# A change to a kernel

A Trainium2 kernel in raw Bass. Each change is traced through the code before it is run; then its result is given, and at the end why.

## The inputs

From the reference program:

~~~python
kernel_name = 'mk_sandwich_d1_jaxref_r8_f3b1ac'
~~~

The reference program's inputs, by name, type and shape:

~~~text
L0_attn_hidden_states: float32 [2, 512, 512]
L0_attn_in_proj_w: float32 [10304, 512]
L0_attn_conv_weight: float32 [6144, 4]
L0_attn_conv_bias: float32 [6144]
L0_attn_dt_bias: float32 [64]
L0_attn_A_log: float32 [64]
L0_attn_D: float32 [64]
L0_attn_norm_weight: float32 [4096]
L0_attn_out_proj_w: float32 [512, 4096]
L0_ffn_gate_q: int32 [1792, 512]
L0_ffn_gate_s: float32 [1792, 4]
L0_ffn_up_q: int32 [1792, 512]
L0_ffn_up_s: float32 [1792, 4]
L0_ffn_down_q: int32 [512, 1792]
L0_ffn_down_s: float32 [512, 14]
~~~

## The kernel

This version passes the check below. Parts that the changes do not touch are left out, as marked.

~~~python
from contextlib import ExitStack
import concourse.bass as bass
from concourse import mybir
F32 = mybir.dt.float32
F32R = mybir.dt.float32r
I32 = mybir.dt.int32
ALU = mybir.AluOpType
ACT = mybir.ActivationFunctionType
P = 128
DM = 512
NB, L = 2, 512
T = NB * L
NH, HD, NS = 64, 64, 128
NG = 8
HG = NH // NG
Q = 128
NC = L // Q
NT = T // Q
KT = DM // P
GW = HG * HD
CT = GW // P
NTILE = 2 + 2 * CT
NCONV = 2 + CT
TAPS = 4
NPAR = NCONV * (TAPS + 1) + 2 * CT
PD, PNW = NCONV * (TAPS + 1), NCONV * (TAPS + 1) + CT
# ... lines 27 to 29 left out
NU = NB * NG
DT, WE, CUM, DEC = range(4)
TILES = [(True, 0), (True, 1), (True, 2), (False, 0), (True, 3), (True, 4), (True, 5), (False, 1), (False, 2), (False, 3)]
# ... lines 33 to 38 left out
def tiles_in_part(p, rounds):
    return [r - p for r in rounds if 0 <= r - p < NT]
def tiles_up_to(n, conv):
    return sum(k == conv for k, _ in TILES[:n])
def last_user(n, same):
# ... lines 44 to 51 stand in the diff
        def sb(name, shape, dt, scope=ctx):
            return scope.enter_context(nc.sbuf_tensor(name, shape, dt))
        xT_hi = sb("xT_hi", [P, KT, T], F32R)
        xT_lo = sb("xT_lo", [P, KT, T], F32R)
        oacc = sb("oacc", [P, NT, DM], F32)
        con = sb("con", [P, 4, P], F32)
# ... lines 58 to 63 left out
        ident, tri, mask4, ones = (con[:, i, :] for i in range(4))
        mix = ExitStack()
        wo_raw = sb("wo_raw", [P, CT, DM], F32, mix)
        w_hi = sb("w_hi", [P, NTILE, KT, P], F32R, mix)
        w_lo = sb("w_lo", [P, NTILE, KT, P], F32R, mix)
        wo_hi = sb("wo_hi", [P, CT, DM], F32R, mix)
        wo_lo = sb("wo_lo", [P, CT, DM], F32R, mix)
        w_raw = sb("w_raw", [P, 2, KT * P], F32, mix)
        xc = sb("xc", [P, NB, NCONV, L], F32, mix)
        gate = sb("gate", [P, NB, CT, L], F32, mix)
        acc = sb("acc", [P, 2, L], F32, mix)
        th = sb("th", [P, L], F32, mix)
        cumb = sb("cumb", [P, 2, HG, Q], F32, mix)
        ecum = sb("ecum", [P, 2, CT, Q], F32, mix)
# ... lines 78 to 81 left out
        ybuf = sb("ybuf", [P, CT, Q], F32, mix)
        ysq = sb("ysq", [P, CT * Q], F32, mix)
        zbuf = sb("zbuf", [P, CT, Q], F32, mix)
        z_hi = sb("z_hi", [P, CT, Q], F32R, mix)
        z_lo = sb("z_lo", [P, CT, Q], F32R, mix)
        hst = sb("hst", [P, HG, HD], F32, mix)
        hdec = sb("hdec", [P, HG, HD], F32, mix)
        tab = sb("tab", [P, NU, 4, NC, HG], F32, mix)
        cur = sb("cur", [P, NB, 4, NC, HG], F32, mix)
        par = sb("par", [P, NG, NPAR], F32, mix)
        cpar = sb("cpar", [P, NB, NPAR], F32, mix)
        hp = sb("hp", [NH, 4], F32, mix)
# ... lines 94 to 96 left out
        xin = sb("xin", [P, 4, DM], F32, ffn)
        f_q = sb("f_q", [P, 2 * DM], I32, ffn)
        f_s = sb("f_s", [P, 2 * DM], F32, ffn)
        f_hi = sb("f_hi", [P, 2, 2 * DM], F32R, ffn)
        f_lo = sb("f_lo", [P, 2, 2 * DM], F32R, ffn)
        f_th = sb("f_th", [P, 2 * NB, L], F32, ffn)
        h_hi = sb("h_hi", [P, FT, T], F32R, ffn)
        h_lo = sb("h_lo", [P, FT, T], F32R, ffn)
        ffn.close()
        bank = [ctx.enter_context(nc.psum_tensor(f"bank{i}", [P, DM], F32)) for i in range(8)]
        B_OP, B_XT, B_S, B_YD, B_YO = bank[3:8]
# ... lines 108 to 113 stand in the diff
        s_scr = sem("s_scr")
        stats, aggr, var_eps, rstd = (sem(n) for n in ("stats", "aggr", "var_eps", "rstd"))
        const_set = sem("const_set")
        normed, xtp, xt_hi_done, xt_lo_done = (sem(n) for n in ("normed", "xtp", "xt_hi_done", "xt_lo_done"))
        wdt_split, dt_mm, pre_pe, pre_act, pre_dve = (
            sem(n) for n in ("wdt_split", "dt_mm", "pre_pe", "pre_act", "pre_dve"))
        ip_done, tap0, taps, th_done, xc_done = (sem(n) for n in ("ip_done", "tap0", "taps", "th_done", "xc_done"))
        tap_step, pre_step = sem("tap_step"), sem("pre_step")
        w_hi_done, w_lo_done, wo_hi_done, wo_lo_done = (
            sem(n) for n in ("w_hi_done", "w_lo_done", "wo_hi_done", "wo_lo_done"))
        cpar_done, cur_done = sem("cpar_done"), sem("cur_done")
        st_done, xt_done, yd_done, yo_done, dh_done, ssq_done, op_done = (
            sem(n) for n in ("st_done", "xt_done", "yd_done", "yo_done", "dh_done", "ssq_done", "op_done"))
        diff_done, e_done, sq_done, z_hi_done = sem("diff_done"), sem("e_done"), sem("sq_done"), sem("z_hi_done")
        sm_done, bt_done, xdt_done, m_done, yl_done, t1_done, y_done, h_done, z_lo_done = (
            sem(n) for n in ("sm_done", "bt_done", "xdt_done", "m_done", "yl_done", "t1_done", "y_done",
                             "h_done", "z_lo_done"))
        ms_done, oacc_done = sem("ms_done"), sem("oacc_done")
        dx_done, xw_done, hd_done, z_done, ysum_half, ysum, r_done = (
            sem(n) for n in ("dx_done", "xw_done", "hd_done", "z_done", "ysum_half", "ysum", "r_done"))
        s_xin = [sem(f"s_xin{i}") for i in range(4)]
        ln1, x2_done, x2n_done, x2tp = (sem(n) for n in ("ln1", "x2_done", "x2n_done", "x2tp"))
# ... lines 136 to 142 left out
        def wait(eng, s, n):
            if not isinstance(n, int) or n > 0:
                eng.wait_ge(s, n)
# ... lines 146 to 163 left out
        def steps(g):
            for b in range(NB):
                for c in range(NC):
                    more = not (b == NB - 1 and last_group(g))
                    yield b, c, g * NB + b, (g * NB + b) * NC + c, more, (g + b), 1 - b
        def wait_tile_read(eng, n, u):
            if TILES[n][0]:
                wait(eng, taps, u * NCONV + tiles_up_to(n + 1, True))
            else:
                wait(eng, xc_done, u * NTILE + n + 1)
# ... lines 174 to 180 left out
            else:
                eng.wait_ge(y_done, u * (NC - 1) + c)
        cumf = cumb[:].rearrange("p s h i -> p (s h i)")
        dt_raw, dt_abs = cumf[0:NH, 0:T], cumf[0:NH, T:2 * T]
        dt_e1 = ecum[:].rearrange("p s k i -> p (s k i)")[0:NH, :]
# ... lines 186 to 200 stand in the diff
                wait(sp, w_hi_done, g * NTILE + n - 1)
                wait(sp, w_lo_done, g * NTILE + n - 1)
                sp.dma_start(w_raw[:, n % 2, :], win[g, :, n, :]).then_inc(s_raw[n % 2], 16)
# ... lines 204 to 240 stand in the diff
                            if SPLIT_AT[n] == st + 1:
                                load_w(g + 1, n)
                        if st == 1:
                            load_wo(g + 1)
                    elif st == 1:
                        sp.wait_ge(wo_lo_done, NG * CT)
                        for t in range(4):
                            load_x(t)
                    elif st == NC:
                        sp.wait_ge(ip_done, NU * NTILE)
                        load_f(0)
            def load_x(t):
                wait(sp, x2tp, t - 3)
                sp.dma_start(xin[:, t % 4, :], x[t * P:(t + 1) * P, :]).then_inc(s_xin[t % 4], 16)
            def load_f(i):
                wait(sp, f_lo_done, i)
                sp.dma_start(f_q[:], gu_q[i]).then_inc(s_fq, 16)
                sp.dma_start(f_s[:], gu_s[i].unsqueeze(0).broadcast_to([P, 2 * DM])).then_inc(s_fs, 16)
            def load_down(i):
                wait(sp, f_lo_done, FT + max(i - 1, 0))
                w = half(i)
                sp.dma_start(f_q[:, w], dn_q[i]).then_inc(s_down[i % 2], 16)
                sp.dma_start(f_s[:, w], dn_s[i].unsqueeze(0).broadcast_to([P, DM])).then_inc(s_down[i % 2], 16)
            groups(sp, body)
            for t in range(4, NT):
                load_x(t)
            with sp.Fori(1, FT) as i:
                load_f(i)
            for i in range(FT):
                load_down(i)
            for t in range(NT):
                sp.wait_ge(y_out[t % 2], t // 2 + 1)
                sp.dma_start(out[t * P:(t + 1) * P, :], oacc[:, t, :]).then_inc(s_out, 16)
# ... lines 274 to 298 stand in the diff
                wait(pe, w_lo_done, g * NTILE + n + 1)
                m, back = last_user(n, BANKS)
                wait_tile_read(pe, m, u - back)
                s = slice(b * L, (b + 1) * L)
                for k in range(KT):
# ... lines 304 to 326 stand in the diff
                pe.wait_ge(ysum, q + 1)
                wait(pe, oacc_done, q)
                nc.tensor.matmul(B_OP[:, 0:1], ysq[:, 0:Q], ones[:, 0:1], start=True, stop=True).then_inc(ssq_done, 1)
            def out_project(g, q, changes):
                pe.wait_ge(z_hi_done, q + 1)
                pe.wait_ge(z_lo_done, q + 1)
                pe.wait_ge(wo_hi_done, (g + 1) * CT)
                pe.wait_ge(wo_lo_done, (g + 1) * CT)
                pe.wait_ge(h_done, changes)
                for k in range(CT):
                    last = split_product(B_OP[:], z_hi[:, k, :], z_lo[:, k, :], wo_hi[:, k, :], wo_lo[:, k, :],
                                         k == 0, k == CT - 1)
                last.then_inc(op_done, 1)
            def by_token(b, c, u, q):
                s = slice(c * Q, (c + 1) * Q)
                pe.wait_ge(xc_done, u * NTILE + ALL_CONV)
                wait(pe, sm_done, q)
                wait(pe, bt_done, q)
                nc.tensor.matmul(B_S[:, 0:Q], xc[:, b, 0, s], xc[:, b, 1, s], start=True, stop=True)
                nc.tensor.transpose(B_S[:, Q:2 * Q], xc[:, b, 0, s], ident).then_inc(st_done, 1)
                wait(pe, xdt_done, q)
                if more_x2 := tiles_in_part(3, [c + NC - 3] if isinstance(u, int) and u == NU - 1 else []):
                    pe.wait_ge(xt_lo_done, NT + more_x2[0] + 1)
                for k in range(CT):
                    last = nc.tensor.transpose(B_XT[:, k * P:(k + 1) * P], xc[:, b, 2 + k, s], ident)
                last.then_inc(xt_done, 1)
            by_token(0, 0, 0, 0)
            def body(g):
                for b, c, u, q, more, gn, bn in steps(g):
                    first = isinstance(q, int) and q == 0
# ... lines 357 to 361 left out
                    for h in range(HG):
                        last = nc.tensor.matmul(B_YD[(h % 2) * HD:(h % 2 + 1) * HD, (h // 2) * Q:(h // 2 + 1) * Q],
# ... lines 364 to 366 left out
                    if c > 0:
                        pe.wait_ge(h_done, nd)
                        wait(pe, t1_done, nd - 1)
                        for k in range(CT):
                            last = nc.tensor.matmul(B_YO[:, k * Q:(k + 1) * Q],
# ... lines 372 to 393 left out
            def transpose_x2(t, steps_used):
# ... lines 395 to 399 left out
                for k in range(KT):
                    last = nc.tensor.transpose(x2_bank(t)[:, k * P:(k + 1) * P], xin[:, t % 4, k * P:(k + 1) * P],
# ... lines 402 to 408 left out
            def pair(j):
                for r in range(2):
# ... lines 411 to 413 left out
                    for b in range(NB):
# ... lines 415 to 420 left out
                        for m, s_mm in ((0, g_mm), (1, u_mm)):
                            for k in range(KT):
                                w = slice(m * DM + k * P, m * DM + (k + 1) * P)
                                last = split_product(bank[4 * r + 2 * b + m][:], f_hi[:, r, w], f_lo[:, r, w],
# ... lines 425 to 431 left out
            def wait_down(i):
                pe.wait_ge(h_hi_done, (i + 1) * NB)
                pe.wait_ge(h_lo_done, (i + 1) * NB)
                pe.wait_ge(f_hi_done, FT + i + 1)
                pe.wait_ge(f_lo_done, FT + i + 1)
            for i in range(FT - 2):
                wait_down(i)
                for t in range(NT):
                    if i == 0 and t % 2 == 0:
                        pe.wait_ge(hbuf_done, (FT - 1) * NB + max(t // 2 - 1, 0))
                    last = down(i, t)
                last.then_inc(dn_mm, 1)
# ... lines 444 to 446 left out
                down(FT - 2, t)
                down(FT - 1, t).then_inc(dn_mm, 1)
        @block.scalar
        def _(act):
# ... lines 451 to 474 stand in the diff
                if conv:
                    act.wait_ge(cpar_done, u + 1)
                    m, back = last_user(n, ACC_SLOTS)
                    wait(act, xc_done, (u - back) * NTILE + m + 1)
                    p0 = k * (TAPS + 1)
                    nc.scalar.activation(acc[:, k % 2, :], bank[BANKS[n]][:], ACT.Identity,
                                         scale=cpar[:, b, p0 + TAPS - 1:p0 + TAPS], bias=cpar[:, b, p0 + TAPS:p0 + TAPS + 1]
                                         ).then_inc(tap0, 1)
                else:
                    wait(act, xc_done, u * NTILE + n)
                    nc.scalar.activation(th[:], bank[BANKS[n]][:], ACT.Tanh, scale=0.5).then_inc(th_done, 1)
            def second_pass(n, u):
                if TILES[n][0]:
# ... lines 488 to 510 stand in the diff
                for h in range(HG):
                    last = nc.scalar.activation(cumb[:, c % 2, h, :], cumb[:, c % 2, h, :], ACT.Relu, scale=-1.0,
                                                bias=cur[:, b, CUM, c, h:h + 1])
                last.then_inc(diff_done, 1)
                act.wait_ge(diff_done, q + 1)
                nc.scalar.activation(cumb[:, c % 2, :, :], cumb[:, c % 2, :, :], ACT.Exp, scale=-1.0).then_inc(e_done, 1)
            act.wait_ge(wdt_split, 2)
            act.wait_ge(dt_mm, NB)
            decays(0, 0, 0, 0)
            def body(g):
                for b, c, u, q, more, gn, bn in steps(g):
                    if nxt := following(b, c, u, more):
                        decays(*nxt, q + 1)
                    slot(SLOTS[c][0] if more else [], bn, u + 1)
                    wait_y(act, u, q, c)
                    wait(act, ssq_done, q)
                    nc.scalar.activation(ysq[:], ybuf[:].rearrange("p k i -> p (k i)"), ACT.Square).then_inc(sq_done, 1)
                    if not last_group(g):
                        for n in range(NTILE):
# ... lines 530 to 538 left out
                    if b == 0 and c == 0:
# ... lines 540 to 542 left out
                        for k in range(CT):
                            nc.scalar.activation(wo_hi[:, k, :], wo_raw[:, k, :], ACT.Copy,
                                                 scale=cpar[:, b, PNW + k:PNW + k + 1]).then_inc(wo_hi_done, 1)
# ... lines 546 to 565 left out
            def pair(j):
                for r in range(2):
# ... lines 568 to 572 left out
                    for b in range(NB):
                        act.wait_ge(g_mm, i * NB + b + 1)
                        wait(act, g_silu, (i - 1) * NB + b + 1)
                        nc.scalar.activation(f_th[:, b, :], bank[4 * r + 2 * b][:], ACT.Tanh, scale=0.5).then_inc(g_th, 1)
                    for b in range(NB):
                        act.wait_ge(hbuf_done, i * NB + b + 1)
                        nc.scalar.activation(h_hi[:, i, b * L:(b + 1) * L], f_th[:, 2 + b, :], ACT.Copy
# ... lines 580 to 583 left out
            for t in range(NT):
                act.wait_ge(shift_done, t + 1)
                wait(act, y_out[t % 2], t // 2)
                nc.scalar.activation(f_th[:, t % 2, :], bank[t][:], ACT.Identity, scale=ln_rs[:, 3 * NT + t:3 * NT + t + 1],
                                     bias=ln_sh[:, t:t + 1]).then_inc(fin_n, 1)
        @block.gpsimd
        def _(pool):
            nc.gpsimd.memset(mhalf[:], -0.5).then_inc(const_set, 1)
            pool.wait_ge(const_set, 1)
            def power(k):
                pool.wait_ge(var_eps, k + 1)
# ... lines 595 to 607 stand in the diff
                return cur[:, b, table, c, :].unsqueeze(2).broadcast_to([P, HG, HD])
            def skip_term(b, c, u, q):
                pool.wait_ge(xc_done, u * NTILE + ALL_CONV)
                pool.wait_ge(cpar_done, u + 1)
                wait(pool, sq_done, q)
                wait(pool, z_done, q)
                nc.gpsimd.tensor_tensor(ybuf[:], xc[:, b, 2:2 + CT, c * Q:(c + 1) * Q],
                                        cpar[:, b, PD:PD + CT].unsqueeze(2).broadcast_to([P, CT, Q]), ALU.mult
                                        ).then_inc(dx_done, 1)
            def state_terms(b, c, u, q):
                nd = u * (NC - 1) + c
                pool.wait_ge(cur_done, u + 1)
                if c < NC - 1:
                    pool.wait_ge(xdt_done, q + 1)
                    wait(pool, dh_done, nd)
                    nc.gpsimd.tensor_tensor(xw[:], xdt[:], over(WE, b, c), ALU.mult).then_inc(xw_done, 1)
                    if c > 0:
                        pool.wait_ge(h_done, nd)
                        nc.gpsimd.tensor_tensor(hdec[:], hst[:], over(DEC, b, c), ALU.mult).then_inc(hd_done, 1)
# ... lines 627 to 679 left out
            with pool.Fori(0, FT // 2 - 1) as j:
                for r in range(2):
                    split_f(j * 2 + r + 1, 1 - r, slice(0, 2 * DM))
            split_f(FT - 1, 1, slice(0, 2 * DM))
# ... lines 684 to 690 left out
        def _(dve):
            def moments(k, src):
                nc.vector.bn_stats(ln_st[:, k, :], src).then_inc(stats, 1)
                dve.wait_ge(stats, k + 1)
                nc.vector.bn_aggr(ln_mv[:, k, :], ln_st[:, k, :]).then_inc(aggr, 1)
                dve.wait_ge(aggr, k + 1)
                nc.vector.tensor_scalar(ln_ve[:, k:k + 1], ln_mv[:, k, 1:2], EPS, None, ALU.add).then_inc(var_eps, 1)
# ... lines 698 to 709 stand in the diff
                    dve.wait_ge(dx_done, q0)
                    dve.wait_ge(e_done, q0)
                    dve.wait_ge(xw_done, (u - 1) * (NC - 1))
                    dve.wait_ge(hd_done, (u - 1) * (NC - 2))
                    if b == 0:
                        dve.wait_ge(wo_hi_done, g * CT)
                if not (isinstance(u, int) and u == 0):
# ... lines 717 to 727 stand in the diff
                    done = u * NCONV + tiles_up_to(n, True)
                    dve.wait_ge(tap0, done + 1)
                    dve.wait_ge(cpar_done, u + 1)
                    p0 = k * (TAPS + 1)
                    for d in range(1, TAPS):
                        last = nc.vector.scalar_tensor_tensor(
                            out=acc[:, k % 2, d:L], in0=bank[BANKS[n]][:, 0:L - d],
                            scalar=cpar[:, b, p0 + TAPS - 1 - d:p0 + TAPS - d], in1=acc[:, k % 2, d:L],
                            op0=ALU.mult, op1=ALU.add)
                        if d < TAPS - 1:
                            last.then_inc(tap_step, 1)
                            dve.wait_ge(tap_step, done * (TAPS - 2) + d)
                    last.then_inc(taps, 1)
                else:
                    dve.wait_ge(th_done, u * NTILE + n + 1)
                    wait(dve, z_done, (u - 1) * NC)
                    nc.vector.scalar_tensor_tensor(out=gate[:, b, k, :], in0=th[:], scalar=1.0,
                                                   in1=bank[BANKS[n]][:], op0=ALU.add, op1=ALU.mult).then_inc(xc_done, 1)
            def second_use(n, b, u):
                conv, k = TILES[n]
                if conv:
                    dve.wait_ge(th_done, u * NTILE + n + 1)
                    wait(dve, dx_done, (u - 1) * NC)
                    wait(dve, yd_done, (u - 1) * NC)
                    wait(dve, yo_done, (u - 1) * (NC - 1))
                    nc.vector.scalar_tensor_tensor(out=xc[:, b, k, :], in0=th[:], scalar=1.0, in1=acc[:, k % 2, :],
                                                   op0=ALU.add, op1=ALU.mult).then_inc(xc_done, 1)
            def slot(tiles, b, u, before_last=None):
                for n in tiles:
                    if n > 0:
                        second_use(n - 1, b, u)
                    if before_last and n == tiles[-1]:
                        before_last()
                    first_use(n, b, u)
            dve.wait_ge(s_par, 16)
            nc.vector.tensor_scalar(par[:, :, PD:PD + 2 * CT], par[:, :, PD:PD + 2 * CT], 0.5, None, ALU.mult
                                    ).then_inc(pre_dve, 1)
            dve.wait_ge(pre_dve, 1)
            nc.vector.tensor_copy(cpar[:, 0, :], par[:, 0, :]).then_inc(cpar_done, 1)
# ... lines 767 to 782 stand in the diff
            nc.vector.tensor_scalar(hp[:, 3:4], hp[:, 2:3], -1.0, None, ALU.mult).then_inc(pre_dve, 1)
            dve.wait_ge(pre_step, 3)
            dve.wait_ge(pre_dve, 4)
            nc.vector.scalar_tensor_tensor(out=dt_h, in0=dt_raw, scalar=0.0, in1=dt_ln, op0=ALU.max, op1=ALU.add
                                           ).then_inc(pre_dve, 1)
            dve.wait_ge(pre_dve, 5)
            nc.vector.tensor_scalar(a_h, dt_h, hp[:, 3:4], None, ALU.mult).then_inc(pre_dve, 1)
            def by_unit(table, b):
# ... lines 791 to 823 stand in the diff
            slot(range(5, NTILE), 0, 0)
            dve.wait_ge(pre_step, 4)
            def mean_square(q):
                dve.wait_ge(ssq_done, q + 1)
                wait(dve, r_done, q)
                nc.vector.tensor_scalar(rms[:, 0:1], B_OP[:, 0:1], 1.0 / GW, EPS, ALU.mult, ALU.add
                                        ).then_inc(ms_done, 1)
            def gather_out(g, t, q):
                dve.wait_ge(op_done, q + 1)
                dve.wait_ge(r_done, q + 1)
                if isinstance(g, int) and g == 0:
                    nc.vector.tensor_scalar(oacc[:, t, :], B_OP[:], rms[:, 1:2], None, ALU.mult).then_inc(oacc_done, 1)
                else:
                    nc.vector.scalar_tensor_tensor(out=oacc[:, t, :], in0=B_OP[:], scalar=rms[:, 1:2], in1=oacc[:, t, :],
                                                   op0=ALU.mult, op1=ALU.add).then_inc(oacc_done, 1)
            def matrix(b, c, u, q):
# ... lines 840 to 842 left out
                nc.vector.tensor_tensor(smask[:], B_S[:, 0:Q], mask4, ALU.mult).then_inc(sm_done, 1)
                nc.vector.tensor_copy(btok[:], B_S[:, Q:2 * Q]).then_inc(bt_done, 1)
# ... lines 845 to 856 left out
            def body(g):
                for b, c, u, q, more, gn, bn in steps(g):
                    first = isinstance(q, int) and q == 0
# ... lines 860 to 864 left out
                    if c > 0:
                        dve.wait_ge(yo_done, nd)
                        dve.wait_ge(s_ecum[c % 2], ecum_loads(u, c) * 32)
                        nc.vector.tensor_tensor(ecum[:, c % 2, :, :], B_YO[:].rearrange("p (k i) -> p k i", k=CT),
                                                ecum[:, c % 2, :, :], ALU.mult).then_inc(t1_done, 1)
                        dve.wait_ge(yl_done, q + 1)
                        dve.wait_ge(t1_done, nd)
                        nc.vector.tensor_tensor(ybuf[:], ybuf[:], ecum[:, c % 2, :, :], ALU.add).then_inc(y_done, 1)
                    if c < NC - 1:
# ... lines 874 to 878 left out
                        else:
                            dve.wait_ge(hd_done, u * (NC - 2) + c)
                            nc.vector.tensor_tensor(hflat, B_OP[:], hdec[:].rearrange("p h d -> p (h d)"), ALU.add
                                                    ).then_inc(h_done, 1)
                    if nxt := following(b, c, u, more):
# ... lines 884 to 889 stand in the diff
                            for t in tiles_in_part(p, [b * NC + c - 1]):
                                x2_part(p, t)
                    if not first:
                        gather_out(g if b or c else g - 1, (b * NC + c - 1) % NT, q - 1)
# ... lines 894 to 896 left out
                    if more:
                        slot(SLOTS[c][1], bn, u + 1, lambda: mean_square(q))
# ... lines 899 to 902 left out
                    if b == 0 and c == 0:
                        for k in range(CT):
                            dve.wait_ge(wo_hi_done, g * CT + k + 1)
                            nc.vector.scalar_tensor_tensor(out=wo_lo[:, k, :], in0=wo_raw[:, k, :],
                                                           scalar=cpar[:, b, PNW + k:PNW + k + 1],
                                                           in1=wo_hi[:, k, :].bitcast(F32), op0=ALU.mult,
                                                           op1=ALU.subtract).then_inc(wo_lo_done, 1)
            def x2_part(p, t):
# ... lines 911 to 923 left out
                else:
                    dve.wait_ge(xt_hi_done, NT + t + 1)
                    sl = slice(t * P, (t + 1) * P)
# ... lines 927 to 984 left out
def lay_out(a):
# ... lines 986 to 994 left out
    win = np.stack([(conv_tiles if conv else gate_tiles)[:, :, k] for conv, k in TILES], axis=2)
    wdt = np.zeros((P, KT, P), np.float32)
# ... lines 997 to 1008 left out
    tri = (i[:, None] <= i[None, :]).astype(np.float32)
    consts = np.stack([np.eye(P, dtype=np.float32), tri, tri * np.float32(0.25), np.ones((P, P), np.float32)], axis=1)
# ... lines 1011 to 1039 left out
~~~

## The check

Each version is built for the chip and then run in the instruction-level simulator with its race detector on. The run must end, and the outputs must be finite and agree with the reference within bounds. A version can fail by a data race, a semaphore race, a deadlock, NaN or inf, wrong values, a read of memory that it has not written, or a refusal by the build. The simulator fills memory that was never written with NaN and refuses most reads of bytes that still belong to an earlier tile.

## Change 1, to the kernel above

~~~diff
--- before.py
+++ after.py
@@ -44,8 +44,10 @@
     back = [m for m in range(n) if same[m] == same[n]]
     return (back[-1], 0) if back else (max(m for m in range(NTILE) if same[m] == same[n]), 1)
 def mixer_and_ffn(nc, x, win, wdt, wo, parg, hpar, consts, gu_q, gu_s, dn_q, dn_s, out):
-    cum_dram = nc.dram_tensor("cum_dram", [NG, NT, HG * Q], F32, kind="Internal").ap()
-    ecum_dram = nc.dram_tensor("ecum_dram", [NG, NT, 2, CT * Q], F32, kind="Internal").ap()
+    cum_dram = nc.dram_tensor("cum_dram", [NH, T], F32, kind="Internal").ap()
+    ecum_dram = nc.dram_tensor("ecum_dram", [NH, T], F32, kind="Internal").ap()
+    cum_rows = cum_dram.rearrange("(g h) (t i) -> g t h i", g=NG, t=NT)
+    ecum_rows = ecum_dram.rearrange("(g k s) (t i) -> g t s k i", g=NG, k=CT, t=NT)
     with ExitStack() as ctx:
         def sem(name):
             return ctx.enter_context(nc.semaphore(name))
@@ -108,6 +110,7 @@
         s_x = [sem(f"s_x{t}") for t in range(NT)]
         s_con, s_par, s_hp, s_wdt = (sem(n) for n in ("s_con", "s_par", "s_hp", "s_wdt"))
         s_raw = [sem(f"s_raw{i}") for i in range(2)]
+        s_first = [sem(f"s_first{n}") for n in range(2, NTILE)]
         s_woraw = sem("s_woraw")
         s_cumb = [sem(f"s_cumb{i}") for i in range(2)]
         s_ecum = [sem(f"s_ecum{i}") for i in range(2)]
@@ -186,15 +189,18 @@
         dt_ln = xc[:, 1, 0:2, :].rearrange("p k i -> p (k i)")[0:NH, :]
         wdt_raw = xc[:, 1, 2, :].rearrange("p (k i) -> p k i", k=KT)
         dt_h, a_h, cum_h, ecum_h = dt_e1, dt_abs, dt_raw, dt_ln
+        first_raw = ([w_raw[:, n, :] for n in range(2)] + [gate[:, 1, k, :] for k in range(CT)]
+                     + [xc[:, 1, k, :] for k in range(3, NCONV)] + [ybuf[:].rearrange("p k i -> p (k i)")])
         a_tok, cum_tok = (v[:].rearrange("p h d -> p (h d)") for v in (xdt, xw))
         diff_tok, w_tok = ysq[:], zbuf[:].rearrange("p k i -> p (k i)")
         block = ctx.enter_context(nc.Block())
         @block.sync
         def _(sp):
-            for t in range(NT):
+            for t in range(4):
                 sp.dma_start(oacc[:, t, :], x[t * P:(t + 1) * P, :]).then_inc(s_x[t], 16)
-            sp.dma_start(con[:], consts).then_inc(s_con, 16)
-            sp.dma_start(wdt_raw, wdt).then_inc(s_wdt, 16)
+                if t == 1:
+                    sp.dma_start(con[:], consts).then_inc(s_con, 16)
+                    sp.dma_start(wdt_raw, wdt).then_inc(s_wdt, 16)
             sp.dma_start(hp[:, 0:2], hpar).then_inc(s_hp, 16)
             sp.dma_start(par[:], parg).then_inc(s_par, 16)
             def load_w(g, n):
@@ -204,37 +210,42 @@
             def load_wo(g):
                 wait(sp, wo_lo_done, g * CT)
                 sp.dma_start(wo_raw[:], wo[g]).then_inc(s_woraw, 16)
-            def load_chunk(g, b, c, u, q):
+            def load_cum(g, b, c, u, q):
                 t = b * NC + c
                 wait(sp, yd_done, q - 1)
-                sp.dma_start(cumb[:, c % 2, :, :].rearrange("p h i -> p (h i)"),
-                             cum_dram[g, t, :].unsqueeze(0).broadcast_to([P, HG * Q])).then_inc(s_cumb[c % 2], 16)
+                sp.dma_start(cumb[:, c % 2, :, :], cum_rows[g, t].unsqueeze(0).broadcast_to([P, HG, Q])
+                             ).then_inc(s_cumb[c % 2], 16)
+            def load_ecum(g, b, c, u):
+                t = b * NC + c
                 if c > 0:
                     wait(sp, y_done, u * (NC - 1) + (0, 0, -1, 1)[c])
                     for par_ in range(2):
-                        sp.dma_start(ecum[par_ * HD:(par_ + 1) * HD, c % 2, :, :].rearrange("p h i -> p (h i)"),
-                                     ecum_dram[g, t, par_, :].unsqueeze(0).broadcast_to([HD, CT * Q])
+                        sp.dma_start(ecum[par_ * HD:(par_ + 1) * HD, c % 2, :, :],
+                                     ecum_rows[g, t, par_].unsqueeze(0).broadcast_to([HD, CT, Q])
                                      ).then_inc(s_ecum[c % 2], 16)
             for n in range(NTILE):
-                load_w(0, n)
+                sp.dma_start(first_raw[n], win[0, :, n, :]).then_inc(s_raw[n] if n < 2 else s_first[n - 2], 16)
+                if n < 4:
+                    sp.dma_start(oacc[:, n + 4, :], x[(n + 4) * P:(n + 5) * P, :]).then_inc(s_x[n + 4], 16)
             load_wo(0)
+            sp.wait_ge(pre_dve, 11)
+            sp.dma_start(cum_dram, cum_h).then_inc(s_scr, 16)
+            sp.wait_ge(s_scr, 16)
+            sp.wait_ge(pre_act, 7)
+            load_cum(0, 0, 0, 0, 0)
+            load_cum(0, 0, 1, 0, 1)
             sp.wait_ge(pre_dve, 15)
-            for g in range(NG):
-                sp.dma_start(cum_dram[g].rearrange("t (h i) -> h t i", h=HG),
-                             cum_h[g * HG:(g + 1) * HG, :].rearrange("h (t i) -> h t i", t=NT)).then_inc(s_scr, 16)
-                for hh in range(2):
-                    sp.dma_start(ecum_dram[g, :, hh, :].rearrange("t (h i) -> h t i", h=CT),
-                                 ecum_h[g * HG + hh:(g + 1) * HG:2, :].rearrange("h (t i) -> h t i", t=NT)
-                                 ).then_inc(s_scr, 16)
-            sp.wait_ge(s_scr, 16 * 3 * NG)
-            load_chunk(0, 0, 0, 0, 0)
-            load_chunk(0, 0, 1, 0, 1)
+            sp.dma_start(ecum_dram, ecum_h).then_inc(s_scr, 16)
+            sp.wait_ge(s_scr, 32)
+            load_ecum(0, 0, 1, 0)
             def body(g):
                 for b, c, u, q, more, gn, bn in steps(g):
                     if c < NC - 2:
-                        load_chunk(g, b, c + 2, u, q + 2)
+                        load_cum(g, b, c + 2, u, q + 2)
+                        load_ecum(g, b, c + 2, u)
                     elif more:
-                        load_chunk(gn, bn, c + 2 - NC, u + 1, q + 2)
+                        load_cum(gn, bn, c + 2 - NC, u + 1, q + 2)
+                        load_ecum(gn, bn, c + 2 - NC, u + 1)
                     st = b * NC + c
                     if not last_group(g):
                         for n in range(NTILE):
@@ -274,25 +285,10 @@
             sp.wait_ge(s_out, 16 * NT)
         @block.tensor
         def _(pe):
-            pe.wait_ge(s_con, 16)
-            for t in range(NT):
-                pe.wait_ge(normed, t + 1)
-                wait(pe, xt_lo_done, t - 1)
-                for k in range(KT):
-                    last = nc.tensor.transpose(bank[t % 2][:, k * P:(k + 1) * P], oacc[:, t, k * P:(k + 1) * P], ident)
-                last.then_inc(xtp, 1)
             def split_product(o, l_hi, l_lo, r_hi, r_lo, first, final):
                 nc.tensor.matmul(o, l_hi, r_hi, start=first, stop=False)
                 nc.tensor.matmul(o, l_hi, r_lo, start=False, stop=False)
                 return nc.tensor.matmul(o, l_lo, r_hi, start=False, stop=final)
-            pe.wait_ge(wdt_split, 2)
-            pe.wait_ge(xt_lo_done, NT)
-            for b in range(NB):
-                s = slice(b * L, (b + 1) * L)
-                for k in range(KT):
-                    last = split_product(bank[2 + b][:], z_hi[:, k, :], z_lo[:, k, :], xT_hi[:, k, s], xT_lo[:, k, s],
-                                         k == 0, k == KT - 1)
-                last.then_inc(dt_mm, 1)
             def project(g, b, n, u):
                 k0 = u * NTILE + n
                 wait(pe, w_hi_done, g * NTILE + n + 1)
@@ -304,23 +300,47 @@
                     last = split_product(bank[BANKS[n]][:], w_hi[:, n, k, :], w_lo[:, n, k, :],
                                          xT_hi[:, k, s], xT_lo[:, k, s], k == 0, k == KT - 1)
                 last.then_inc(ip_done, 1)
-            for n in range(2):
-                project(0, 0, n, 0)
-            pe.wait_ge(pre_dve, 6)
-            for src, o in ((dt_h, bank[4]), (a_h, bank[5])):
+            def transpose_x(t):
+                pe.wait_ge(normed, t + 1)
+                wait(pe, xt_lo_done, t - 3)
+                for k in range(KT):
+                    last = nc.tensor.transpose(bank[4 + t % 4][:, k * P:(k + 1) * P], oacc[:, t, k * P:(k + 1) * P], ident)
+                last.then_inc(xtp, 1)
+            def dt_product(b):
+                pe.wait_ge(xt_lo_done, (b + 1) * NC)
+                s = slice(b * L, (b + 1) * L)
+                for k in range(KT):
+                    last = split_product(bank[3 + b][:], z_hi[:, k, :], z_lo[:, k, :], xT_hi[:, k, s], xT_lo[:, k, s],
+                                         k == 0, k == KT - 1)
+                last.then_inc(dt_mm, 1)
+            pe.wait_ge(s_con, 16)
+            for t in range(NC + 1):
+                transpose_x(t)
+            pe.wait_ge(wdt_split, 2)
+            dt_product(0)
+            transpose_x(NC + 1)
+            project(0, 0, 0, 0)
+            transpose_x(NC + 2)
+            transpose_x(NC + 3)
+            project(0, 0, 1, 0)
+            dt_product(1)
+            project(0, 0, 2, 0)
+            def by_tokens(src, o):
                 for t in range(NT):
                     last = nc.tensor.transpose(o[:, t * NH:(t + 1) * NH], src[:, t * P:(t + 1) * P], ident[0:NH, 0:NH])
                 last.then_inc(pre_pe, 1)
-            project(0, 0, 2, 0)
+            pe.wait_ge(pre_dve, 6)
+            by_tokens(a_h, bank[6])
+            pe.wait_ge(pre_dve, 7)
+            nc.tensor.matmul(bank[7][:], tri, a_tok, start=True, stop=True).then_inc(pre_pe, 1)
+            nc.tensor.matmul(bank[4][:], ones, a_tok, start=True, stop=True).then_inc(pre_pe, 1)
+            project(0, 0, 3, 0)
             pe.wait_ge(pre_dve, 8)
-            nc.tensor.matmul(bank[6][:], tri, a_tok, start=True, stop=True).then_inc(pre_pe, 1)
-            nc.tensor.matmul(bank[7][:], ones, a_tok, start=True, stop=True).then_inc(pre_pe, 1)
-            project(0, 0, 3, 0)
-            pe.wait_ge(pre_dve, 9)
             for t in range(NT):
-                last = nc.tensor.transpose(bank[4 + t // 4][0:NH, (t % 4) * P:(t % 4 + 1) * P],
+                last = nc.tensor.transpose(bank[5 + t // 4][0:NH, (t % 4) * P:(t % 4 + 1) * P],
                                            cum_tok[:, t * NH:(t + 1) * NH], ident)
             last.then_inc(pre_pe, 1)
+            by_tokens(dt_h, bank[3])
             for n in range(4, NTILE):
                 project(0, 0, n, 0)
             def sum_squares(q):
@@ -451,24 +471,22 @@
             act.wait_ge(s_wdt, 16)
             nc.scalar.activation(z_hi[:], wdt_raw, ACT.Copy).then_inc(wdt_split, 1)
             def split_w(g, n):
-                act.wait_ge(s_raw[n % 2], (g * (NTILE // 2) + n // 2 + 1) * 16)
+                if isinstance(g, int) and g == 0:
+                    act.wait_ge(s_raw[n] if n < 2 else s_first[n - 2], 16)
+                    src = first_raw[n]
+                else:
+                    act.wait_ge(s_raw[n % 2], ((g - 1) * (NTILE // 2) + n // 2 + 2) * 16)
+                    src = w_raw[:, n % 2, :]
                 wait(act, ip_done, ((g - 1) * NB + 1) * NTILE + n + 1)
-                nc.scalar.activation(w_hi[:, n, :, :].rearrange("p k c -> p (k c)"), w_raw[:, n % 2, :], ACT.Copy
-                                     ).then_inc(w_hi_done, 1)
+                nc.scalar.activation(w_hi[:, n, :, :].rearrange("p k c -> p (k c)"), src, ACT.Copy).then_inc(w_hi_done, 1)
+            act.wait_ge(s_hp, 16)
+            nc.scalar.activation(hp[:, 2:3], hp[:, 1:2], ACT.Exp).then_inc(pre_act, 1)
             for t in range(NT):
                 act.wait_ge(xtp, t + 1)
-                nc.scalar.activation(xT_hi[:, :, t * P:(t + 1) * P], bank[t % 2][:].rearrange("p (k i) -> p k i", k=KT),
+                nc.scalar.activation(xT_hi[:, :, t * P:(t + 1) * P], bank[4 + t % 4][:].rearrange("p (k i) -> p k i", k=KT),
                                      ACT.Copy).then_inc(xt_hi_done, 1)
-            for n in range(2):
-                split_w(0, n)
-            act.wait_ge(s_hp, 16)
-            nc.scalar.activation(hp[:, 2:3], hp[:, 1:2], ACT.Exp).then_inc(pre_act, 1)
-            act.wait_ge(pre_dve, 2)
-            nc.scalar.activation(dt_abs, dt_abs, ACT.Exp, scale=-1.0).then_inc(pre_act, 1)
-            act.wait_ge(pre_dve, 3)
-            nc.scalar.activation(dt_ln, dt_e1, ACT.Ln).then_inc(pre_act, 1)
-            for n in range(2, NTILE):
-                split_w(0, n)
+                if t > 2:
+                    split_w(0, t - 3)
             def first_pass(n, b, u):
                 conv, k = TILES[n]
                 act.wait_ge(ip_done, u * NTILE + n + 1)
@@ -488,23 +506,30 @@
                     act.wait_ge(taps, u * NCONV + tiles_up_to(n + 1, True))
                     wait(act, xc_done, u * NTILE + n)
                     nc.scalar.activation(th[:], acc[:, TILES[n][1] % 2, :], ACT.Tanh, scale=0.5).then_inc(th_done, 1)
+            first_pass(0, 0, 0)
+            act.wait_ge(pre_dve, 2)
+            nc.scalar.activation(dt_abs, dt_abs, ACT.Exp, scale=-1.0).then_inc(pre_act, 1)
+            first_pass(1, 0, 0)
+            act.wait_ge(pre_dve, 3)
+            nc.scalar.activation(dt_ln, dt_e1, ACT.Ln).then_inc(pre_act, 1)
+            for n in range(NT - 3, NTILE):
+                split_w(0, n)
+            second_pass(0, 0)
             def slot(tiles, b, u):
                 for n in tiles:
                     if n > 0:
                         second_pass(n - 1, u)
                     first_pass(n, b, u)
-            slot(range(4), 0, 0)
-            act.wait_ge(pre_pe, 4)
-            act.wait_ge(pre_dve, 10)
+            slot([2, 3], 0, 0)
+            act.wait_ge(pre_dve, 9)
             nc.scalar.activation(w_tok, diff_tok, ACT.Exp).then_inc(pre_act, 1)
             for b in range(NB):
                 o = tab[:, b::NB, DEC, :, :].rearrange("p g c h -> p c g h")
-                i_ = bank[7][:, b * (DM // 2):(b + 1) * (DM // 2)].rearrange("p (c g h) -> p c g h", c=NC, h=HG)
+                i_ = bank[4][:, b * (DM // 2):(b + 1) * (DM // 2)].rearrange("p (c g h) -> p c g h", c=NC, h=HG)
                 nc.scalar.activation(o, i_, ACT.Exp).then_inc(pre_act, 1)
-            slot([4], 0, 0)
-            act.wait_ge(pre_dve, 13)
+            act.wait_ge(pre_dve, 11)
             nc.scalar.activation(ecum_h, cum_h, ACT.Exp).then_inc(pre_act, 1)
-            slot(range(5, NTILE), 0, 0)
+            slot(range(4, NTILE), 0, 0)
             def decays(b, c, u, q):
                 act.wait_ge(s_cumb[c % 2], cumb_loads(u, c) * 16)
                 act.wait_ge(cur_done, u + 1)
@@ -595,13 +620,15 @@
                 nc.gpsimd.tensor_tensor(ln_rs[:, k:k + 1], ln_ve[:, k:k + 1], mhalf[:], ALU.pow).then_inc(rstd, 1)
             def split_w(g, n):
                 pool.wait_ge(w_hi_done, g * NTILE + n + 1)
-                nc.gpsimd.tensor_tensor(w_lo[:, n, :, :].rearrange("p k c -> p (k c)"), w_raw[:, n % 2, :],
+                src = first_raw[n] if isinstance(g, int) and g == 0 else w_raw[:, n % 2, :]
+                nc.gpsimd.tensor_tensor(w_lo[:, n, :, :].rearrange("p k c -> p (k c)"), src,
                                         w_hi[:, n, :, :].rearrange("p k c -> p (k c)").bitcast(F32), ALU.subtract
                                         ).then_inc(w_lo_done, 1)
             for t in range(NT):
                 power(t)
-            pool.wait_ge(wdt_split, 1)
-            nc.gpsimd.tensor_tensor(z_lo[:], wdt_raw, z_hi[:].bitcast(F32), ALU.subtract).then_inc(wdt_split, 1)
+                if t == 1:
+                    pool.wait_ge(wdt_split, 1)
+                    nc.gpsimd.tensor_tensor(z_lo[:], wdt_raw, z_hi[:].bitcast(F32), ALU.subtract).then_inc(wdt_split, 1)
             for n in range(NTILE):
                 split_w(0, n)
             def over(table, b, c):
@@ -698,12 +725,17 @@
             def normalize(k, dst, src):
                 dve.wait_ge(rstd, k + 1)
                 return nc.vector.tensor_scalar(dst, src, ln_mv[:, k, 0:1], ln_rs[:, k:k + 1], ALU.subtract, ALU.mult)
-            for t in range(NT + 1):
+            for t in range(NT + 3):
                 if t < NT:
                     dve.wait_ge(s_x[t], 16)
                     moments(t, oacc[:, t, :])
-                if t > 0:
+                if 0 < t <= NT:
                     normalize(t - 1, oacc[:, t - 1, :], oacc[:, t - 1, :]).then_inc(normed, 1)
+                if t > 2:
+                    dve.wait_ge(xt_hi_done, t - 2)
+                    sl = slice((t - 3) * P, (t - 2) * P)
+                    nc.vector.tensor_tensor(xT_lo[:, :, sl], bank[4 + (t - 3) % 4][:].rearrange("p (k i) -> p k i", k=KT),
+                                            xT_hi[:, :, sl].bitcast(F32), ALU.subtract).then_inc(xt_lo_done, 1)
             def copy_params(g, b, u):
                 if not (isinstance(u, int) and u < 2):
                     q0 = (u - 1) * NC
@@ -717,11 +749,6 @@
                     nc.vector.tensor_copy(cpar[:, b, :], par[:, g, :]).then_inc(cpar_done, 1)
                 nc.vector.tensor_copy(cur[:, b, :, :, :].rearrange("p k c h -> p (k c h)"),
                                       tab[:, u, :, :, :].rearrange("p k c h -> p (k c h)")).then_inc(cur_done, 1)
-            for t in range(NT):
-                dve.wait_ge(xt_hi_done, t + 1)
-                sl = slice(t * P, (t + 1) * P)
-                nc.vector.tensor_tensor(xT_lo[:, :, sl], bank[t % 2][:].rearrange("p (k i) -> p k i", k=KT),
-                                        xT_hi[:, :, sl].bitcast(F32), ALU.subtract).then_inc(xt_lo_done, 1)
             def first_use(n, b, u):
                 conv, k = TILES[n]
                 if conv:
@@ -767,16 +794,18 @@
             dve.wait_ge(s_hp, 16)
             dve.wait_ge(dt_mm, NB)
             for b in range(NB):
-                last = nc.vector.tensor_scalar(dt_raw[:, b * L:(b + 1) * L], bank[2 + b][0:NH, :], hp[:, 0:1], None, ALU.add)
+                last = nc.vector.tensor_scalar(dt_raw[:, b * L:(b + 1) * L], bank[3 + b][0:NH, :], hp[:, 0:1], None, ALU.add)
             last.then_inc(pre_step, 1)
             dve.wait_ge(pre_step, 1)
             nc.vector.scalar_tensor_tensor(out=dt_abs, in0=dt_raw, scalar=-1.0, in1=dt_raw, op0=ALU.mult, op1=ALU.max
                                            ).then_inc(pre_dve, 1)
+            first_use(0, 0, 0)
             dve.wait_ge(pre_act, 2)
             nc.vector.tensor_scalar(dt_e1, dt_abs, 1.0, None, ALU.add).then_inc(pre_dve, 1)
             dve.wait_ge(pre_dve, 3)
             nc.vector.scalar_tensor_tensor(out=dt_abs, in0=dt_e1, scalar=-1.0, in1=dt_abs, op0=ALU.add, op1=ALU.subtract
                                            ).then_inc(pre_step, 1)
+            first_use(1, 0, 0)
             dve.wait_ge(pre_step, 2)
             dve.wait_ge(pre_act, 3)
             nc.vector.tensor_tensor(dt_ln, dt_ln, dt_abs, ALU.subtract).then_inc(pre_step, 1)
@@ -791,33 +820,33 @@
                 return tab[:, b::NB, table, :, :].rearrange("p g c h -> p c g h")
             def by_token(flat, b):
                 return flat[:, b * (DM // 2):(b + 1) * (DM // 2)].rearrange("p (c g h) -> p c g h", c=NC, h=HG)
-            slot([0], 0, 0)
+            second_use(0, 0, 0)
             dve.wait_ge(pre_pe, 1)
-            for b in range(NB):
-                last = nc.vector.tensor_scalar(by_unit(DT, b), by_token(bank[4][:], b), 0.5, None, ALU.mult)
-            last.then_inc(pre_dve, 1)
+            nc.vector.tensor_copy(a_tok, bank[6][:]).then_inc(pre_dve, 1)
+            slot([2], 0, 0)
             dve.wait_ge(pre_pe, 2)
-            nc.vector.tensor_copy(a_tok, bank[5][:]).then_inc(pre_dve, 1)
-            slot([1], 0, 0)
+            nc.vector.tensor_copy(cum_tok, bank[7][:]).then_inc(pre_dve, 1)
             dve.wait_ge(pre_pe, 3)
-            nc.vector.tensor_copy(cum_tok, bank[6][:]).then_inc(pre_dve, 1)
+            dve.wait_ge(pre_dve, 8)
+            nc.vector.tensor_tensor(diff_tok, bank[4][:], cum_tok, ALU.subtract).then_inc(pre_dve, 1)
+            slot([3], 0, 0)
             dve.wait_ge(pre_pe, 4)
-            dve.wait_ge(pre_dve, 9)
-            nc.vector.tensor_tensor(diff_tok, bank[7][:], cum_tok, ALU.subtract).then_inc(pre_dve, 1)
+            for k in range(2):
+                nc.vector.tensor_copy(cum_h[:, k * 4 * P:(k + 1) * 4 * P], bank[5 + k][0:NH, :]).then_inc(pre_dve, 1)
             for b in range(NB):
                 last = nc.vector.tensor_copy(by_unit(CUM, b), by_token(cum_tok, b))
             last.then_inc(pre_dve, 1)
-            slot([2, 3], 0, 0)
             dve.wait_ge(pre_pe, 5)
-            for k in range(2):
-                nc.vector.tensor_copy(cum_h[:, k * 4 * P:(k + 1) * 4 * P], bank[4 + k][0:NH, :]).then_inc(pre_dve, 1)
+            for b in range(NB):
+                last = nc.vector.tensor_scalar(by_unit(DT, b), by_token(bank[3][:], b), 0.5, None, ALU.mult)
+            last.then_inc(pre_dve, 1)
             dve.wait_ge(pre_act, 4)
             for b in range(NB):
                 last = nc.vector.tensor_scalar(by_unit(WE, b), by_token(w_tok, b), 0.5, None, ALU.mult)
             last.then_inc(pre_dve, 1)
-            slot([4], 0, 0)
             dve.wait_ge(pre_act, 7)
             nc.vector.tensor_scalar(ecum_h, ecum_h, 0.5, None, ALU.mult).then_inc(pre_dve, 1)
+            slot([4], 0, 0)
             dve.wait_ge(pre_dve, 15)
             copy_params(0, 0, 0)
             nc.vector.memset(oacc[:, NT - 1, :], 0.0).then_inc(pre_step, 1)
@@ -884,6 +913,8 @@
                         matrix(*nxt, q + 1)
                     if c == 0 and more:
                         copy_params(gn, bn, u + 1)
+                    if first:
+                        dve.wait_ge(s_scr, 32)
                     slot(SLOTS[c][0] if more else [], bn, u + 1)
                     if last_group(g):
                         for p in (3, 2, 1):
~~~

### Trace

1. Hunks in order.
- DRAM scratch becomes `[NH, T]` for cum and ecum, with views `cum_rows` and `ecum_rows`.
- Eight semaphores `s_first` are added.
- `first_raw` gives ten landing places: `w_raw` 0-1, `gate[:, 1, 0..3]`, `xc[:, 1, 3..5]` and `ybuf`.
- SP: x loads are split 4 + 4, `load_chunk` becomes `load_cum` and `load_ecum`, and there are two scratch stores on `s_scr`.
- PE: x transposes move to banks 4-7 and dt products to banks 3-4. The token products are reordered over banks 3-7.
- ACT: split source, `s_raw` counts, interleaved passes, DEC from bank 4.
- Pool: split source, z_lo after `power(1)`.
- DVE: `xT_lo` joins the LN loop, the prologue is reordered, and a wait `s_scr, 32` is added when `first`.

2. DRAM views. Old head order was `ecum_h[g * HG + hh:(g + 1) * HG:2]`, so head = 8g + 2k + hh. The new `(g k s)` gives 8g + 2k + s, the same. `cum_rows[g, t]` is [8, 128], broadcast to [128, 8, 128], against `cumb[:, c % 2, :, :]` of [128, 8, 128]. `ecum_rows[g, t, par_]` is [4, 128], broadcast to [64, 4, 128], and matches its destination. The SBUF side takes partitions from dim 0 only, as the Trainium skill's SBUF page requires. Shapes and values agree.

3. `first_raw` sizes. Each piece is 512 floats: KT*P = L = CT*Q = 512. The list has 2 + 4 + 3 + 1 = 10 entries. `wdt_raw` is `xc[:, 1, 2]` and `dt_ln` is `xc[:, 1, 0:2]`, so entries 6-8 at `xc[:, 1, 3..5]` are disjoint from both. `diff_tok` and `w_tok` use ysq and zbuf, not ybuf.

4. Are those places overwritten before the split reads them? Pool's split waits `w_hi_done`, so w_lo_done n+1 means ACT has read too. The first DVE write of `gate[:, 1, 0]` is tile 3 of u = 1, after `th_done`, after `ip_done`. PE has by then passed `project(0, 0, 9, 0)`, which waits w_lo_done >= 10. The same chain covers all gate and xc entries.
ybuf is entry 9, and its next writer is Pool's `skip_term`. ACT's read is ordered by `w_hi_done`. Pool's own read comes from an earlier Pool instruction. The Trainium skill's GPSIMD page says core k serves its own 16 partitions and starts N+1 after finishing its share of N; both instructions are elementwise on the same partitions. `state_terms`, just before it on Pool, waits xdt_done 1, which follows PE's `project(0, 0, 9, 0)` and its wait w_lo_done >= 10, so write after read stays ordered.

5. `s_raw` counts. Group 0 gives each `s_raw[n]` 16. For g = 1, n = 0 the wait is (0 + 0 + 2) * 16 = 32; n = 8 waits (0 + 4 + 2) * 16 = 96 = 16 + 5*16. For g = 2, n = 0 it is (5 + 2) * 16 = 112. `load_w(1, 0)` waits w_hi_done and w_lo_done >= 9, so no second load is in flight during the first wait. Each `s_first` has one DMA.

6. LN pipeline. Transposes t = 0..7 use banks 4, 5, 6, 7, 4, 5, 6, 7. t = 4 waits xt_lo_done 1, t = 7 waits 4: exactly the previous user. DVE trip t = 3 processes xT_lo 0 from bank 4, trip 10 processes 7 from bank 7.
Can it stall? PE needs xt_lo 4 for `dt_product(0)`; DVE trip 6 makes it after xt_hi 4, which needs only transpose 3. Trip 7 needs xt_hi 5, from transpose 4, already before the product. Trip 8 needs transpose 5, before project 0. Trip 9 needs transpose 6, after project 0, which needs w_hi 1 (ACT after t = 3) and w_lo 1 (Pool after power 7, whose var_eps 8 comes at the start of trip 7). Trip 10 needs transpose 7, also before project 1. No cycle.

7. Products. `dt_product(0)` waits xt_lo 4, so batch 0 is complete for project 0; `dt_product(1)` waits 8. It writes bank 4 after xT_lo 4 was read. z_lo comes through `wdt_split` 2. `project` for n = 2, by BANKS (left out), can wait at most for a read of tile 0 or 1. `first_use(0)` and `first_use(1)` need dt_mm 2 and ACT's passes, all before project 2 in PE order, so either choice closes.

8. pre_dve renumbered: par 1, dt_abs 2, dt_e1 3, hp 4, dt_h 5, a_h 6, a_tok 7, cum_tok 8, diff 9, cum_h 10 and 11, CUM 12, DT 13, WE 14, ecum_h 15. PE waits 6, 7, 8 precede a_h, a_tok and cum_tok reads; dt_h follows later. ACT waits 9 for diff and 11 for cum_h. SP waits 11 and 15. All match.
pre_pe: a_h 1, tri 2, ones 3, cum 4, dt_h 5; DVE reads banks 6, 7, 4, 5 and 6, then 3 behind those numbers. pre_act: hp 1, dt_abs 2, Ln 3, w_tok 4, DEC 5 and 6, ecum 7; unchanged.

9. Bank reuse. `by_tokens(a_h, bank[6])` follows xt_lo 8. `ones` into bank 4 follows DVE's dt_raw read, through pre_dve 6. The cum transposes into bank 6 follow a_tok, pre_dve 8 > 7. Bank 3 takes dt_h after the same dt_raw read.
DVE diff and ACT DEC both read bank 4: the PSUM page says read against read collides too. ACT's `wait_ge(pre_dve, 9)` orders DEC after diff. `by_token(0,0,0,0)` then writes B_S = bank 5 and B_XT = bank 4; it waits for the conv tiles' xc_done, and DVE passes `pre_act, 7` before slot [4]. Closed.

10. Prologue hand run. ACT first_pass(0) → tap0 1 → DVE first_use(0), taps 1. ACT exp pre_act 2, first_pass(1); DVE dt_e1, first_use(1), taps 2. ACT Ln, splits 5..9, second_pass(0) gives th_done 1; DVE second_use(0) xc_done 1. ACT second_pass(1) waits xc_done 1, first_pass(2) reuses acc slot 0 after xc_done 1. DVE a_tok, then slot [2] gives xc 2, taps 3. ACT second_pass(2), then first_pass(3) waits xc_done 3, from second_use(2) at the head of DVE slot [3]. DVE reaches that after pre_pe 3, which precedes PE's project 3. Then pre_pe 4 and 5, cum_h, ACT ecum, DVE 15, slot [4]. Each tile keeps its order and tap_step counts hold. No cycle.

11. Scratch overlap. dt_raw is cumb slot 0 and dt_abs slot 1. `load_cum(0,0,0)` overwrites cum_h: the DRAM store is complete at s_scr 16 and ACT's Exp read at pre_act 7. Slot 1 held a_h, read by PE at pre_pe 1, before pre_dve 11. `load_ecum(0,0,1)` overwrites half of dt_h: PE's read is pre_pe 5, before pre_dve 15. Only one store is outstanding at the s_scr 16 wait, so it cannot be met by another.

12. ecum_h occupies `xc[:, 1, 0:2]` while its store runs. Could unit 1's conv tile 0 overwrite it? SP no longer holds the first chunk's cum load behind that store. The added `dve.wait_ge(s_scr, 32)` stands before the first slot of u + 1 at q = 0, and every later write follows it on DVE. Closed.

13. Every count, bank and alias followed here closes. The riskiest new access is the ybuf landing place, closed by Pool's wait for xdt_done 1 with `w_hi_done`; next is ecum_h in xc, closed by `dve.wait_ge(s_scr, 32)`. The left-out BANKS and SLOTS tables leave a small doubt. The forecast is a pass.

Verdict before the run: it passes the check (chance of passing: 85 in 100).

### Result

The version passed the check.

## Why change 1 passed

A near version failed with a data race:

~~~text
RaceCondition: Single-core race (core 0)
WRITE(cumb) without proper synchronization with prior op READ(cumb) which is Activation instruction #33, but this WRITE is only synchronized with Activation instructions through #29. The current op is SDMA packets on HWDGE queue of SP (qSPDynamicHW) engines 0,1,2,3,4,5,6,7,8,9,10,11,12,13,14,15 (#24 on engine 0).
Prior Instruction I-3691 : ACT Activation wait:S[pre_dve]>=11 out=[dt.float32@xc_set+3072:[[6144, 64], [1, 1024]]] in=[dt.float32@cumb_set:[[2048, 64], [1, 1024]], 0, 1, 0] func=ActivationFunctionType.Exp  update:S[pre_act]++1
[cut]
~~~

From that version to this one:

~~~diff
--- before.py
+++ after.py
@@ -232,4 +232,5 @@
             sp.dma_start(cum_dram, cum_h).then_inc(s_scr, 16)
             sp.wait_ge(s_scr, 16)
+            sp.wait_ge(pre_act, 7)
             load_cum(0, 0, 0, 0, 0)
             load_cum(0, 0, 1, 0, 1)
@@ -913,4 +914,6 @@
                     if c == 0 and more:
                         copy_params(gn, bn, u + 1)
+                    if first:
+                        dve.wait_ge(s_scr, 32)
                     slot(SLOTS[c][0] if more else [], bn, u + 1)
                     if last_group(g):
~~~

The most easily broken place is the reuse of `cumb` as its own source. `cum_h` is `dt_raw`, that is `cumf[0:NH, 0:T]`: the first 1024 floats per partition, exactly slot 0 (8 × 128). Two readers must finish before `load_cum(0, 0, 0, 0, 0)` overwrites it. The store to `cum_dram` is closed by `sp.wait_ge(s_scr, 16)`. ScalarE's `nc.scalar.activation(ecum_h, cum_h, ACT.Exp)` is closed by `sp.wait_ge(pre_act, 7)`, since its increment is the seventh (1, 2, 3, 4, then two DEC, then this one).

The near version lacks that wait. `pre_dve` 11 only says that `cum_h` is written; it starts the Exp and the store alike. Its message names the pair: the SP DMA's WRITE(cumb) against the Activation that waits `S[pre_dve]>=11`, reads 1024 elements on 64 partitions of `cumb` and updates `pre_act`.

Before the change SP waited `pre_dve` 15 ahead of both chunk loads. That count follows DVE's `dve.wait_ge(pre_act, 7)`, so the Exp was covered indirectly; moving the cum load earlier lost the cover.

The rule, from the architecture page, is that engines synchronize only through semaphores: each reader on another engine needs a chain, its own or a shared one, to the overwriting DMA.

On a chip. No chip run of this version is shown, and a pass in the simulator leaves that open.

The trace in hindsight. The forecast was right. Step 11 decided it: it names both readers of `cum_h`, "the DRAM store is complete at s_scr 16 and ACT's Exp read at pre_act 7". The recount gives 7, and the near version's message confirms that this order is needed. Step 13 ranked the ybuf landing place as riskiest, while the shown failure lies in step 11's `cumb`. Step 7 rests on the left-out BANKS, step 9 on the value of ALL_CONV and step 10 on ACC_SLOTS; the pass settles those doubts for the simulator only. Step 12 does not need the values in SLOTS, because the added wait stands ahead of the first printed `slot` call for unit 1, whichever tiles that call takes.

To carry over. When a change issues a load earlier into a buffer that doubles as scratch, list every reader of the old bytes on every engine and check that a wait on the issuing queue still covers each one; a later wait may have covered several at once.
